# Second-layer attention stage: adding the first MoE's gathered expert rows into the node features

A Trainium2 kernel in raw Bass, reviewed for correctness before it was run.

## The reference

~~~python
import numpy as np
import jax
import jax.numpy as jnp
def _softmax(x, axis=-1):
    return jax.nn.softmax(x, axis=axis)
def _gelu(x):
    return jax.nn.gelu(x, approximate=True)
def _silu(x):
    return jax.nn.silu(x)
def _sigmoid(x):
    return jax.nn.sigmoid(x)
def _layernorm(x, axis=-1, eps=1e-05):
    m = jnp.mean(x, axis=axis, keepdims=True)
    v = jnp.var(x, axis=axis, keepdims=True)
    return (x - m) / jnp.sqrt(v + eps)
def _scatter_add(tgt, idx, src, axis=0):
    return tgt.at[idx].add(src)
def _segment_sum(src, seg, n):
    return jax.ops.segment_sum(src, seg, n)
kernel_name = 'mk_gnn_ffn_d2_gnn_r8_45d8c4'
def setup_inputs(seed: int=0):
    np.random.seed(seed)
    _w = jnp.asarray
    def _rec_inputs():
        import jax
        import jax.numpy as jnp
        _gk = jax.random.key(seed)
        x = -0.0001126 + 1 * jax.random.normal(jax.random.fold_in(_gk, 1), (6250, 256), jnp.float32)
        src = jax.random.randint(jax.random.fold_in(_gk, 2), (100000,), 0, 6250, jnp.int32)
        dst = jnp.minimum((6250 * jax.random.uniform(jax.random.fold_in(_gk, 3), (100000,)) ** 2.0).astype(jnp.int32), 49999)
        _o = jnp.argsort(dst, stable=True)
        src = src[_o]
        dst = dst[_o]
        edge_type_8 = jax.random.randint(jax.random.fold_in(_gk, 12), (100000,), 0, 8, jnp.int32)
        return (x, src, dst, edge_type_8)
    x, src, dst, edge_type_8 = _rec_inputs()
    def _L0_gnn_setup():
        import jax, jax.numpy as jnp
        import numpy as np
        N, E, R, H, D = (3750, 37500, 8, 8, 32)
        IN_F = 256
        NEG_SLOPE = 0.2
        key = jax.random.key(seed)
        k = jax.random.split(key, 6)
        x = jax.random.normal(k[0], (N, IN_F), dtype=jnp.float32)
        W = jax.random.normal(k[1], (R, H * D, IN_F), dtype=jnp.float32) * 0.05
        attn_src = jax.random.normal(k[2], (H, D), dtype=jnp.float32) * 0.1
        attn_dst = jax.random.normal(k[3], (H, D), dtype=jnp.float32) * 0.1
        edge_index = jax.random.randint(k[4], (2, E), 0, N, dtype=jnp.int64) if jax.config.read('jax_enable_x64') else jax.random.randint(k[4], (2, E), 0, N, dtype=jnp.int32)
        edge_type = jax.random.randint(k[5], (E,), 0, R, dtype=edge_index.dtype)
        return dict(x=x, W=W, attn_src=attn_src, attn_dst=attn_dst, edge_index=edge_index, edge_type=edge_type)
    _L0_gnn_all = _L0_gnn_setup()
    _L0_gnn_in = {k: v for k, v in _L0_gnn_all.items() if k in ('W', 'attn_src', 'attn_dst')}
    del _L0_gnn_all
    def _L0_ffn_setup():
        import jax, jax.numpy as jnp
        import numpy as np
        B, K, D = (512, 16, 256)
        E = 32
        H = int(D * 0.25)
        key = jax.random.key(seed)
        ks = jax.random.split(key, 7)
        d_rs = D ** (-0.5)
        h_rs = H ** (-0.5)
        x = jax.random.normal(ks[0], (B, K, D), dtype=jnp.float32)
        router_w = jax.random.uniform(ks[1], (E, D), jnp.float32, -d_rs, d_rs)
        router_b = jax.random.uniform(ks[2], (E,), jnp.float32, -d_rs, d_rs)
        W1 = jax.random.uniform(ks[3], (E, D, H), jnp.float32, -h_rs, h_rs)
        b1 = jax.random.uniform(ks[4], (E, H), jnp.float32, -h_rs, h_rs)
        W2 = jax.random.uniform(ks[5], (E, H, D), jnp.float32, -d_rs, d_rs)
        b2 = jax.random.uniform(ks[6], (E, D), jnp.float32, -d_rs, d_rs)
        return {'x': x, 'router_w': router_w, 'router_b': router_b, 'W1': W1, 'b1': b1, 'W2': W2, 'b2': b2}
    _L0_ffn_all = _L0_ffn_setup()
    _L0_ffn_in = {k: v for k, v in _L0_ffn_all.items() if k in ('router_w', 'router_b', 'W1', 'b1', 'W2', 'b2')}
    del _L0_ffn_all
    def _L1_gnn_setup():
        import jax, jax.numpy as jnp
        import numpy as np
        N, IN_CH, HEADS, OUT_CH, E = (6250, 256, 4, 64, 100000)
        key = jax.random.key(seed)
        k1, k2, k3, k4, k5 = jax.random.split(key, 5)
        x = jax.random.normal(k1, (N, IN_CH), dtype=jnp.float32)
        edge_index = jax.random.randint(k2, (2, E), 0, N, dtype=jnp.int64)
        bw = float(np.sqrt(6.0 / (IN_CH + HEADS * OUT_CH)))
        ba = float(np.sqrt(6.0 / (HEADS + OUT_CH)))
        weight = jax.random.uniform(k3, (IN_CH, HEADS * OUT_CH), jnp.float32, -bw, bw)
        attn_l = jax.random.uniform(k4, (HEADS, OUT_CH), jnp.float32, -ba, ba)
        attn_r = jax.random.uniform(k5, (HEADS, OUT_CH), jnp.float32, -ba, ba)
        return {'x': x, 'edge_index': edge_index, 'weight': weight, 'attn_l': attn_l, 'attn_r': attn_r}
    _L1_gnn_all = _L1_gnn_setup()
    _L1_gnn_in = {k: v for k, v in _L1_gnn_all.items() if k in ('weight', 'attn_l', 'attn_r')}
    del _L1_gnn_all
    def _L1_ffn_setup():
        import jax, jax.numpy as jnp
        import numpy as np
        TOP_K = 2
        LN_EPS = 1e-05
        key = jax.random.key(seed)
        ks = jax.random.split(key, 8)
        B, S, D, E, H = (16, 1024, 256, 8, 1024)
        x = jax.random.normal(ks[0], (B, S, D), dtype=jnp.float32)
        Wr = jax.random.normal(ks[1], (D, E), dtype=jnp.float32) * 0.1
        br = jnp.zeros((E,), dtype=jnp.float32)
        ln_g = jnp.ones((E, D), dtype=jnp.float32)
        ln_b = jnp.zeros((E, D), dtype=jnp.float32)
        W1 = jax.random.normal(ks[2], (E, D, H), dtype=jnp.float32) * (1.0 / np.sqrt(D))
        b1 = jnp.zeros((E, H), dtype=jnp.float32)
        W2 = jax.random.normal(ks[3], (E, H, D), dtype=jnp.float32) * (1.0 / np.sqrt(H))
        b2 = jnp.zeros((E, D), dtype=jnp.float32)
        return {'x': x, 'Wr': Wr, 'br': br, 'ln_g': ln_g, 'ln_b': ln_b, 'W1': W1, 'b1': b1, 'W2': W2, 'b2': b2}
    _L1_ffn_all = _L1_ffn_setup()
    _L1_ffn_in = {k: v for k, v in _L1_ffn_all.items() if k in ('Wr', 'br', 'ln_g', 'ln_b', 'W1', 'b1', 'W2', 'b2')}
    del _L1_ffn_all
    return {'x': x, 'src': src, 'dst': dst, 'edge_type_8': edge_type_8, 'L0_gnn_W': _L0_gnn_in['W'], 'L0_gnn_attn_src': _L0_gnn_in['attn_src'], 'L0_gnn_attn_dst': _L0_gnn_in['attn_dst'], 'L0_ffn_router_w': _L0_ffn_in['router_w'], 'L0_ffn_router_b': _L0_ffn_in['router_b'], 'L0_ffn_W1': _L0_ffn_in['W1'], 'L0_ffn_b1': _L0_ffn_in['b1'], 'L0_ffn_W2': _L0_ffn_in['W2'], 'L0_ffn_b2': _L0_ffn_in['b2'], 'L1_gnn_weight': _L1_gnn_in['weight'], 'L1_gnn_attn_l': _L1_gnn_in['attn_l'], 'L1_gnn_attn_r': _L1_gnn_in['attn_r'], 'L1_ffn_Wr': _L1_ffn_in['Wr'], 'L1_ffn_br': _L1_ffn_in['br'], 'L1_ffn_ln_g': _L1_ffn_in['ln_g'], 'L1_ffn_ln_b': _L1_ffn_in['ln_b'], 'L1_ffn_W1': _L1_ffn_in['W1'], 'L1_ffn_b1': _L1_ffn_in['b1'], 'L1_ffn_W2': _L1_ffn_in['W2'], 'L1_ffn_b2': _L1_ffn_in['b2']}
def reference(x, src, dst, edge_type_8, L0_gnn_W, L0_gnn_attn_src, L0_gnn_attn_dst, L0_ffn_router_w, L0_ffn_router_b, L0_ffn_W1, L0_ffn_b1, L0_ffn_W2, L0_ffn_b2, L1_gnn_weight, L1_gnn_attn_l, L1_gnn_attn_r, L1_ffn_Wr, L1_ffn_br, L1_ffn_ln_g, L1_ffn_ln_b, L1_ffn_W1, L1_ffn_b1, L1_ffn_W2, L1_ffn_b2):
    import jax
    import jax.numpy as jnp
    def _L0_gnn_ref(x, W, attn_src, attn_dst, edge_index, edge_type):
        import jax, jax.numpy as jnp
        import numpy as np
        N, E, R, H, D = (3750, 37500, 8, 8, 32)
        IN_F = 256
        NEG_SLOPE = 0.2
        n = x.shape[0]
        r = W.shape[0]
        h, d = attn_src.shape
        h_all = jnp.einsum('nf,rof->rno', x, W).reshape(r, n, h, d)
        src, dst = (edge_index[0], edge_index[1])
        h_src = h_all[edge_type, src]
        h_dst = h_all[edge_type, dst]
        scores = jnp.einsum('ehd,hd->eh', h_src, attn_src) + jnp.einsum('ehd,hd->eh', h_dst, attn_dst)
        scores = jnp.where(scores > 0, scores, NEG_SLOPE * scores)
        amax = jnp.maximum(jax.ops.segment_max(scores, dst, num_segments=n), 0.0)
        w = jnp.exp(scores - amax[dst])
        denom = jax.ops.segment_sum(w, dst, num_segments=n) + 1e-12
        w = w / denom[dst]
        msg = h_src * w[..., None]
        out = jax.ops.segment_sum(msg, dst, num_segments=n)
        return out.reshape(n, h * d)
    def _L0_ffn_ref(x, router_w, router_b, W1, b1, W2, b2):
        import jax, jax.numpy as jnp
        import numpy as np
        B, K, D = (512, 16, 256)
        E = 32
        H = int(D * 0.25)
        xf = x.reshape(-1, D)
        logits = xf @ router_w.T + router_b
        idx = jnp.argmax(logits, axis=-1)
        w1t = jnp.take(W1, idx, axis=0)
        h = jnp.einsum('nd,ndh->nh', xf, w1t) + jnp.take(b1, idx, axis=0)
        h = jax.nn.relu(h)
        w2t = jnp.take(W2, idx, axis=0)
        out = jnp.einsum('nh,nhd->nd', h, w2t) + jnp.take(b2, idx, axis=0)
        out = jax.nn.relu(out)
        return out.reshape(x.shape)
    def _L1_gnn_ref(x, edge_index, weight, attn_l, attn_r):
        import jax, jax.numpy as jnp
        import numpy as np
        N, IN_CH, HEADS, OUT_CH, E = (6250, 256, 4, 64, 100000)
        heads, out_ch = attn_l.shape
        n = x.shape[0]
        xt = jnp.matmul(x, weight).reshape(-1, heads, out_ch)
        row, col = (edge_index[0], edge_index[1])
        alpha_l = jnp.einsum('ehd,hd->eh', xt[row], attn_l)
        alpha_r = jnp.einsum('ehd,hd->eh', xt[col], attn_r)
        alpha = jax.nn.softmax(jax.nn.leaky_relu(alpha_l + alpha_r, 0.01), axis=1)
        tmp = jnp.einsum('nh,nhd->nd', alpha[:n], xt[col[:n]])
        out = jnp.broadcast_to(tmp[:, None, :], (n, heads, out_ch))
        return out.reshape(n, heads * out_ch)
    def _L1_ffn_ref(x, Wr, br, ln_g, ln_b, W1, b1, W2, b2):
        import jax, jax.numpy as jnp
        import numpy as np
        TOP_K = 2
        LN_EPS = 1e-05
        B, S, D = x.shape
        N = B * S
        xt = x.reshape(N, D)
        logits = xt @ Wr + br
        probs = jax.nn.softmax(logits, axis=-1)
        top_p, top_idx = jax.lax.top_k(probs, TOP_K)
        weights = top_p / top_p.sum(axis=-1, keepdims=True)
        mu = xt.mean(axis=-1, keepdims=True)
        var = ((xt - mu) ** 2).mean(axis=-1, keepdims=True)
        xn = (xt - mu) * jax.lax.rsqrt(var + LN_EPS)
        xe = xn[None, :, :] * ln_g[:, None, :] + ln_b[:, None, :]
        h = jax.nn.gelu(jnp.einsum('end,edh->enh', xe, W1) + b1[:, None, :], approximate=False)
        y = jnp.einsum('enh,ehd->end', h, W2) + b2[:, None, :]
        y_tok = jnp.transpose(y, (1, 0, 2))
        sel = jnp.take_along_axis(y_tok, top_idx[:, :, None], axis=1)
        out = (weights[:, :, None] * sel).sum(axis=1)
        return out.reshape(B, S, D)
    edge_index = jnp.stack([src, dst])
    x = x + _L0_gnn_ref(_layernorm(x, axis=-1), L0_gnn_W, L0_gnn_attn_src, L0_gnn_attn_dst, edge_index, edge_type_8)
    x = x + _L0_ffn_ref(_layernorm(x, axis=-1)[None], L0_ffn_router_w, L0_ffn_router_b, L0_ffn_W1, L0_ffn_b1, L0_ffn_W2, L0_ffn_b2)[0]
    x = x + _L1_gnn_ref(_layernorm(x, axis=-1), edge_index, L1_gnn_weight, L1_gnn_attn_l, L1_gnn_attn_r)
    x = x + _L1_ffn_ref(_layernorm(x, axis=-1)[None], L1_ffn_Wr, L1_ffn_br, L1_ffn_ln_g, L1_ffn_ln_b, L1_ffn_W1, L1_ffn_b1, L1_ffn_W2, L1_ffn_b2)[0]
    return x
_drawn_inputs = setup_inputs
def setup_inputs(seed=0):
    import zlib
    import numpy as np
    out = dict(_drawn_inputs(seed))
    spreads = {'L1_ffn_br': (0.0, 0.1),
     'L1_ffn_ln_g': (1.0, 0.2),
     'L1_ffn_ln_b': (0.0, 0.1),
     'L1_ffn_b1': (0.0, 0.1),
     'L1_ffn_b2': (0.0, 0.1)}
    factors = {}
    for name, (base, spread) in spreads.items():
        noise = np.random.default_rng([zlib.crc32(name.encode()), seed]).standard_normal(out[name].shape)
        drawn = base * np.exp(spread * noise) if base else spread * noise
        out[name] = jnp.asarray(drawn.astype(out[name].dtype))
    for name, factor in factors.items():
        out[name] = (out[name] * factor).astype(out[name].dtype)
    return out
~~~

## The kernel before

This version passed the check below.

Parts that the change does not touch are left out, as marked.

~~~python
import concourse.bass as bass
from concourse import mybir
from contextlib import ExitStack
F32 = mybir.dt.float32
I32 = mybir.dt.int32
F16 = mybir.dt.float16
BF16 = mybir.dt.bfloat16
ALU = mybir.AluOpType
ACT = mybir.ActivationFunctionType
AX = mybir.AxisListType
P = 128
N = 6250
D = 256
DC = D // P
NT = -(-N // P)
TAIL = N - (NT - 1) * P
NPAD = NT * P
E = 100000
R, H0, HD0 = 8, 8, 32
H1, HD1 = 4, 64
E0, F0 = 32, 64
E1, F1 = 8, 1024
EPS = 1e-5
W0 = D + H0
G = 2
GE = G * P
GROUPS0 = (E + NT * (GE - 1)) // GE + 1
SG = 4
STEPS0 = -(-GROUPS0 // SG)
ST = SG * G
WK = P // H0
WS0 = WK // SG
WIN0 = -(-STEPS0 // WS0)
STEPS = WIN0 * WS0
GT = WIN0 * WK
GC = -(-(GT + 1) // P)
RING = 8
LAG = WS0 + 1
K18 = WK + 2
MW = GE + 4
XW = D + 2
NOWHERE = float(1 << 20)
BITS = 64
# ... lines 44 to 72 left out
class Stage:
# ... lines 74 to 82 left out
    def sb(self, name, shape, dt=F32):
        return self.ctx.enter_context(self.nc.sbuf_tensor(f"{self.name}_{name}", shape, dt))
    def banks(self, n=8):
        return [self.ctx.enter_context(self.nc.psum_tensor(f"{self.name}_bank{i}", [P, 512], F32)) for i in range(n)]
    def sem(self, name):
        self.sems.append(self.nc.alloc_semaphore(f"{self.name}_{name}"))
# ... lines 89 to 122 left out
class Norm:
    def __init__(self, nc, s, k, banks, known=None, work=None):
# ... lines 125 to 133 left out
        self.t_ok = Count(s, "xnT_ready", 2)
    def tile_stats(self, v, ch, t0, t1):
        with v.Fori(0, (t1 - t0) // 6) as i:
            for u in range(6):
                self.nc.vector.bn_stats(col(self.k.stats, i * 6 + t0 + u), col(self.k.x, i * 6 + t0 + u)).then_inc(self.dve, 1)
        for t in range(t1 - (t1 - t0) % 6, t1):
            self.nc.vector.bn_stats(col(self.k.stats, t), col(self.k.x, t)).then_inc(self.dve, 1)
        ch.n = ch.n + t1 - t0
        v.wait_ge(self.dve, ch.n)
    def statistics(self, v, ch):
        nc = self.nc
# ... lines 145 to 147 left out
        v.sem_inc(self.var_ok, 1)
        v.wait_ge(self.sd_ok, 1)
        rsqrt_newton(nc, ch, self.rstd[:, :], tmp, var, self.sd[:, :])
        self.xn_ok.start(v)
    def root(self, act):
        act.wait_ge(self.var_ok, 1)
        self.nc.scalar.activation(self.sd[:, :], self.var[:, :], ACT.Sqrt).then_inc(self.sd_ok, 1)
        self.t_ok.start(act)
    def normalise(self, v, t, u):
# ... lines 157 to 204 left out
def relation_rows(nc, a, k):
    with Stage(nc, "rows") as s:
        bank = s.banks()
        norm = Norm(nc, s, k, bank[0:2])
        EP, EL = 125, E // 125
# ... lines 210 to 263 left out
        def _(pool):
# ... lines 265 to 275 left out
            for j in range(2):
                nc.gpsimd.indirect_dma_start(win[:, j, :], None, k.dst_s.rearrange("(e o) -> e o", o=1),
                                             bass.IndirectOffsetOnAxis(pos_i[:, j:j + 1], 0)).then_inc(wins, 16)
            pool.wait_ge(at_ok, 1)
            for c in range(GC):
                nc.gpsimd.indirect_dma_start(g_row[:, c, :], None, k.row_s.rearrange("(e o) -> e o", o=1),
                                             bass.IndirectOffsetOnAxis(at_i[:, c:c + 1], 0)).then_inc(grouped, 16)
                nc.gpsimd.indirect_dma_start(g_dst[:, c, :], None, k.dst_s.rearrange("(e o) -> e o", o=1),
                                             bass.IndirectOffsetOnAxis(at_i[:, c:c + 1], 0)).then_inc(grouped, 16)
            pool.wait_ge(cleared, 7)
            for n in range(WIN0 // MC0):
# ... lines 287 to 308 left out
        def _(sp):
            line = lambda ap: ap.rearrange("(o e) -> o e", o=1)
            def load_x(j):
                t0, t1 = quarter[j], min(quarter[j + 1], NT - 1)
                sp.dma_start(k.x[:, t0:t1, :], a["x"][t0 * P:t1 * P, :].rearrange("(t p) f -> p t f", p=P)).then_inc(loaded[j], 16)
            vectors(sp, 0, "L0_gnn_attn_src")
            for j in range(2):
                sp.dma_start(wn[:, j * R // 2:(j + 1) * R // 2], a["L0_gnn_W"][j * R // 2:(j + 1) * R // 2].rearrange("r (c p) f -> p r c f", p=P)).then_inc(weights[j], 16)
            with nc.allow_non_contiguous_dma(reason="the first edge of each run of 128, attention vectors"):
# ... lines 318 to 329 left out
                sp.wait_ge(cleared, 2)
                sp.dma_start(k.x[0:TAIL, NT - 1, :], a["x"][(NT - 1) * P:N, :]).then_inc(loaded[3], 16)
                sp.wait_ge(cleared, 5)
                sp.dma_start(k.node_tab[0:1, :], ends_f[:, :]).then_inc(node_st, 16)
                stored.start(sp)
                for t in range(NT):
# ... lines 336 to 350 left out
                    if t == 16:
                        sp.wait_ge(node_ok, 1)
                        sp.dma_start(k.node_tab[1:1 + GC * P, :].rearrange("(c p) e -> p c e", p=P), node[:, :, :]).then_inc(node_st, 16)
                        sp.dma_start(k.local_tab.rearrange("(c p) e -> p c e", p=P), local16[:, :, :]).then_inc(node_st, 16)
# ... lines 355 to 366 left out
        def _(act):
# ... lines 368 to 377 left out
            def root(j):
                part = slice(quarter[j], quarter[j + 1])
                act.wait_ge(norm.var_ok, j + 1)
                nc.scalar.activation(norm.sd[:, part], norm.var[:, part], ACT.Sqrt).then_inc(norm.sd_ok, 1)
            root(0)
            norm.t_ok.start(act)
# ... lines 384 to 395 left out
        def _(v):
# ... lines 397 to 404 left out
            v.sem_inc(consts, 1)
            def stats(j):
                v.wait_ge(loaded[j], 16 if j < 3 else 32)
                for t in range(quarter[j], quarter[j + 1]):
                    last = nc.vector.bn_stats(k.stats[:, t, :], k.x[:, t, :])
# ... lines 410 to 414 left out
            def scales(j):
                part = slice(quarter[j], quarter[j + 1])
                v.wait_ge(norm.sd_ok, j + 1)
                rsqrt_newton(nc, ch, norm.rstd[:, part], norm.tmp[:, part], norm.var[:, part], norm.sd[:, part])
            def edge_rows():
# ... lines 420 to 497 left out
            def turn3():
                ch.link(nc.vector.tensor_copy(local16[:, :, :], turned[:, 1, :, :]))
                v.sem_inc(node_ok, 1)
                ch.link(nc.vector.tensor_copy(turned[:, 2, :, :], type_i[:, :, :]))
                v.sem_inc(turn_ok, 1)
            def keep(n, j):
                to = (k.edge_row, k.minus_local, k.type_f)[n]
                v.wait_ge(turn_ps, n * G + j + 1)
                nc.vector.tensor_scalar(to[:, :].rearrange("p (g j) -> p g j", j=G)[:, :, j], bank[7][:, 0:GT], -1.0 if n == 1 else 1.0, None, ALU.mult).then_inc(turn_free, 1)
            def turn5():
                v.wait_ge(block_in, 16)
# ... lines 509 to 527 left out
            turns_at = {1: edge_rows, 2: positions, 3: cuts, 5: block_lines, 7: groups, 9: turn0, 11: turn1, 13: turn2, 15: turn3, 26: first_edges, 28: keep_first, 32: turn5}
            stats_at = {0: (stats, 1), 1: (variance, 1), 3: (scales, 1), 6: (stats, 2), 8: (variance, 2), 10: (scales, 2),
                        12: (stats, 3), 14: (variance, 3), 16: (scales, 3)}
            norm.normalise(v, 0, 0)
            norm.normalise(v, 1, 1)
# ... lines 533 to 607 left out
def attend0(nc, a, k):
    with Stage(nc, "sum") as s:
        bank = s.banks()
        pick_b, side_b, w_b, sum_b = bank[0:2], bank[2], bank[3], bank[4:8]
        DVE, PE = mybir.EngineType.DVE, mybir.EngineType.PE
# ... lines 613 to 622 left out
        S = H0 * K18 + 2
# ... lines 624 to 631 left out
        GAIN = 2 * P + 8
# ... lines 633 to 646 left out
        def _(pool):
# ... lines 648 to 651 left out
            for n in range(STEPS0):
                if n >= RING:
                    pool.wait_ge(summed, (n - RING + 1) * SG)
                for t in range(n * ST, (n + 1) * ST):
                    nc.gpsimd.indirect_dma_start(ring[:, t % (RING * ST), :], None, k.h_tab,
                                                 bass.IndirectOffsetOnAxis(k.edge_row[:, t:t + 1], 0)).then_inc(gathered[n % RING], 16)
        @block.sync
        def _(sp):
# ... lines 660 to 720 left out
        def _(v):
# ... lines 722 to 812 left out
            for n in range(STEPS0 + LAG + 1):
# ... lines 814 to 816 left out
                old = new
                new = unpacked(nc, DVE, k.blocks[0:1, m:m + 1], BITS, SG, NT - 1) if adding else None
                if scoring:
                    relation(n)
# ... lines 821 to 925 left out
def settle(nc, a, k):
    with Stage(nc, "settle") as s:
        CH = 7
        x = s.sb("x", [P, 2, CH, D])
        den = s.sb("denominator", [P, NT, H0])
        cleared, dve, mean_ok, x_ok = (s.sem(n) for n in ("cleared", "dve", "mean_ready", "x_ready"))
        loaded = [s.sem(f"x_loaded{u}") for u in range(2)]
        block = s.block()
        assert NT % CH == 0
        @block.sync
        def _(sp):
            sp.wait_ge(cleared, 1)
            for n in range(NT // CH):
                if n >= 2:
                    sp.wait_ge(x_ok, (n - 1) * CH)
                t0, t1 = n * CH, (n + 1) * CH
                if t1 < NT:
                    sp.dma_start(x[:, n % 2, :, :], a["x"][t0 * P:t1 * P, :].rearrange("(t p) f -> p t f", p=P)).then_inc(loaded[n % 2], 16)
                else:
                    sp.dma_start(x[:, n % 2, 0:CH - 1, :], a["x"][t0 * P:(t1 - 1) * P, :].rearrange("(t p) f -> p t f", p=P)).then_inc(loaded[n % 2], 16)
                    sp.dma_start(x[0:TAIL, n % 2, CH - 1, :], a["x"][(NT - 1) * P:N, :]).then_inc(loaded[n % 2], 16)
        @block.gpsimd
        def _(pool):
            nc.gpsimd.memset(x[:, 0, CH - 1, :], 0.0).then_inc(cleared, 1)
            for t in range(NT):
                n, u = divmod(t, CH)
                if u == 0:
                    pool.wait_ge(loaded[n % 2], 16 * (n // 2 + 1) if t < NT - CH else 16 * (n // 2 + 2))
                pool.wait_ge(mean_ok, t + 1)
                nc.gpsimd.tensor_tensor(k.x[:, t, :], k.x[:, t, :], x[:, n % 2, u, :], ALU.add).then_inc(x_ok, 1)
        @block.vector
        def _(v):
            ch = Chain(v, dve)
            ch.link(nc.vector.tensor_scalar(den[:, :, :], k.acc[:, :, D:W0], 1e-12, None, ALU.add))
            ch.link(nc.vector.reciprocal(den[:, :, :], den[:, :, :]))
# ... lines 961 to 963 left out
            def tile_stats(t):
                v.wait_ge(x_ok, t + 1)
                nc.vector.bn_stats(col(k.stats, t), col(k.x, t))
            for t in range(4):
                finish(t)
# ... lines 969 to 979 left out
class Route:
# ... lines 981 to 986 left out
    def work_in(self, s, bank):
        experts, top, self.bank = self.K, self.top, bank
        K, T = experts, self.tiles
# ... lines 990 to 1002 left out
        self.iotas, self.picked, self.counted = s.sem("route_iotas"), s.sem("picked"), s.sem("counted")
        self.per = NT * K // 4 if NT * K > 512 else NT * K
        self.chunks = NT * K // self.per
        assert self.per <= 512 and self.chunks * self.per == NT * K
# ... lines 1007 to 1022 left out
    def vector(self, v, ch):
        nc, K = self.nc, self.K
        v.wait_ge(self.iotas, 1)
        self.choose(v, ch)
        ch.link(nc.vector.tensor_scalar(self.valid[:, :], self.k.col[:, :], float(TAIL), None, ALU.is_lt))
        ch.link(nc.vector.tensor_copy(self.mask[:, :, :], self.pick[0][:, :, :]))
        for j in range(1, self.top):
# ... lines 1030 to 1057 left out
        T = self.tiles
# ... lines 1059 to 1072 left out
def moe0(nc, a, k):
    with Stage(nc, "moe0") as s:
# ... lines 1075 to 1079 left out
        T = route.tiles
# ... lines 1081 to 1096 left out
        def _(pool):
            route.pool()
            for t in range(NT):
                u, m = t % 4, P if t < NT - 1 else TAIL
                pool.wait_ge(row_ok, t + 1)
                nc.gpsimd.indirect_dma_start(k.xs0, bass.IndirectOffsetOnAxis(k.rows0[0:m, t:t + 1], 0), xi[0:m, u, :], None).then_inc(scattered[u], 16)
            for u in range(4):
                pool.wait_ge(scattered[u], 16 * ((NT - u + 3) // 4))
# ... lines 1105 to 1109 left out
        def _(sp):
# ... lines 1111 to 1119 left out
            def save(i, u):
                y_ok.done(sp, i * 4 + u)
                sp.dma_start(rows(k.ys0, (i * 4 + u) * P, P), y[:, u, :]).then_inc(out_ok.sems[u], 16)
            turns(sp, T, 4, save)
            out_ok.all(sp, T)
# ... lines 1125 to 1146 left out
        def _(v):
            ch = Chain(v, norm.dve)
            ch.link(nc.vector.memset(hid[:, :, :], 0.0))
            norm.statistics(v, ch)
# ... lines 1151 to 1159 left out
            route.vector(v, ch)
            ch.link(nc.vector.tensor_copy(k.rows0[:, :], route.place[0][:, :]))
            v.sem_inc(route_ok, 1)
            def send(i, u):
# ... lines 1164 to 1171 left out
            with v.Fori(0, T // 4) as i:
                e = registers(nc, mybir.EngineType.DVE, route.expert[0:1, bass.ds(i * 4, 4)], E0 - 1)
                for u in range(4):
                    h_ps.done(v, i * 4 + u)
# ... lines 1176 to 1181 left out
        def _(pe):
# ... lines 1183 to 1187 left out
            norm.t_ps.start(pe)
            lg_ps.start(pe)
            def product(t, u):
                norm.t_ok.done(pe, t)
                lg_ok.slot(pe, t)
                for c in range(DC):
                    last = nc.tensor.matmul(bank[2 + u][:, 0:E0], norm.xT[:, u, c * P:(c + 1) * P], rw[:, c, :], start=(c == 0), stop=(c == DC - 1))
                last.then_inc(lg_ps.sem, 1)
            norm.feed(pe, product)
            route.tensor(pe)
            pe.wait_ge(route_ok, 1)
            pe.wait_ge(loaded, 5 * 16)
            for n in (x_ps, h_ps, ht_ps, y_ps):
                n.start(pe)
            def turn(i, u):
                pe.wait_ge(tile_in[u], (i + 1) * 16)
                for c in range(DC):
                    last = nc.tensor.transpose(bank[2 * u + 1][:, D + c * P:D + (c + 1) * P], xi[:, u, c * P:(c + 1) * P], k.ident[:, :])
                last.then_inc(x_ps.sem, 1)
            for u in range(4):
                turn(0, u)
            with pe.Fori(0, T // 4) as i:
                e = registers(nc, mybir.EngineType.PE, route.expert[0:1, bass.ds(i * 4, 4)], E0 - 1)
                for u in range(4):
                    x_ok.done(pe, i * 4 + u)
                    for c in range(DC):
                        last = nc.tensor.matmul(bank[2 * u][:, 0:F0], xT[:, u, c * P:(c + 1) * P], col(w1[:, c], e[u]),
                                                start=(c == 0), stop=(c == DC - 1))
                    last.then_inc(h_ps.sem, 1)
                for u in range(4):
                    y_add.slot(pe, i * 4 + u)
                    turn(i + 1, u)
                for u in range(4):
                    h_ok.done(pe, i * 4 + u)
                    nc.tensor.transpose(bank[2 * u][:, 3 * P:4 * P], hid[:, u, :], k.ident[:, :]).then_inc(ht_ps.sem, 1)
                for u in range(4):
                    ht_ok.done(pe, i * 4 + u)
                    x_ok.done(pe, i * 4 + 4 + u)
                    nc.tensor.matmul(bank[2 * u + 1][:, 0:D], hT[:, u, :], col(w2, e[u]), start=True, stop=True).then_inc(y_ps.sem, 1)
def attend1(nc, a, k):
    with Stage(nc, "gnn1") as s:
        bank = s.banks()
        CH, SLOTS, SETS = 7, 8, 4
        CHUNKS, GROUPS = NT // CH, NT // 4
        mean, rstd, var, sd, tmp = (s.sb(n, [P, NT]) for n in ("mean", "rstd", "var", "sd", "tmp"))
        y = s.sb("expert_rows", [P, SLOTS, D])
        xn, xT = s.sb("xn", [P, 2, D]), s.sb("xnT", [P, 2, D])
        W = D + 2 * H1
        w, wT = s.sb("w", [P, DC, W]), s.sb("wT", [P, DC, D])
        ablk = s.sb("attn_blocks", [P, DC, 2 * H1])
        g = s.sb("rows_out", [P, SLOTS, W])
        got, left = s.sb("gathered", [P, SETS, 4, W]), s.sb("row_half", [P, SETS, 4, H1])
        al, ex = s.sb("alpha", [P, 4, H1]), s.sb("exp", [P, 4, H1])
        mx, sm, prod, red = s.sb("max", [P, 4]), s.sb("sum", [P, 4]), s.sb("products", [P, 4, H1, HD1]), s.sb("reduced", [P, 4, HD1])
        loaded, cleared, wt_ps, wt_ok, v_ps, v_ok = (s.sem(n) for n in ("weights_loaded", "cleared", "wT_in_psum", "wT_ready", "v_in_psum", "v_ready"))
        brought = [s.sem(f"expert_rows_gathered{u}") for u in range(SLOTS)]
        node_ok, stat_ok, var_ok, sd_ok, dve = (s.sem(n) for n in ("x_summed", "stats_ready", "var_ready", "sd_ready", "dve"))
        xn_ok, t_ps, t_ok, xt_ps = (s.sem(n) for n in ("xn_ready", "xnT_in_psum", "xnT_ready", "products_in_psum"))
        g_ok, stored = s.sem("rows_ready"), [s.sem(f"rows_stored{u}") for u in range(SLOTS)]
        tables = s.sem("tables_written")
        arrived = [s.sem(f"arrived{g}") for g in range(SETS)]
        used, al_ok, ex_ok, x_ok = s.sem("gathered_used"), s.sem("alpha_ready"), s.sem("exp_ready"), s.sem("x_ready")
        assert NT % CH == 0 and NT % 4 == 1
        size = lambda n: 4 if n < GROUPS else 1
        block = s.block()
        @block.gpsimd
        def _(pool):
            nc.gpsimd.memset(ablk[:, :, :], 0.0).then_inc(cleared, 1)
            for t in range(NT):
                m = P if t < NT - 1 else TAIL
                if t >= SLOTS:
                    pool.wait_ge(node_ok, t - SLOTS + 1)
                nc.gpsimd.indirect_dma_start(y[0:m, t % SLOTS, :], None, k.ys0, bass.IndirectOffsetOnAxis(k.rows0[0:m, t:t + 1], 0)).then_inc(brought[t % SLOTS], 16)
            pool.wait_ge(tables, 1)
            for n in range(GROUPS + 1):
                if n >= SETS:
                    pool.wait_ge(used, n - SETS + 1)
                for u in range(size(n)):
                    t = n * 4 + u
                    nc.gpsimd.indirect_dma_start(got[:, n % SETS, u, :], None, k.g_tab, bass.IndirectOffsetOnAxis(k.dst_i[:, t:t + 1], 0)).then_inc(arrived[n % SETS], 16)
                    nc.gpsimd.indirect_dma_start(left[:, n % SETS, u, :], None, k.l_tab, bass.IndirectOffsetOnAxis(k.src_i[:, t:t + 1], 0)).then_inc(arrived[n % SETS], 16)
        @block.sync
        def _(sp):
            sp.dma_start(w[:, :, 0:D], a["L1_gnn_weight"].rearrange("(c p) o -> p c o", p=P)).then_inc(loaded, 16)
            sp.wait_ge(cleared, 1)
            with nc.allow_non_contiguous_dma(reason="short vectors onto partitions"):
                for j, name in enumerate(("L1_gnn_attn_r", "L1_gnn_attn_l")):
                    for h in range(H1):
                        p0 = h * HD1 % P
                        sp.dma_start(ablk[p0:p0 + HD1, h * HD1 // P, j * H1 + h:j * H1 + h + 1],
                                     a[name][h:h + 1, :].rearrange("a b -> b a")).then_inc(loaded, 16)
            for t in range(NT):
                sp.wait_ge(g_ok, t + 1)
                sp.dma_start(k.g_tab[t * P:(t + 1) * P, :], g[:, t % SLOTS, :]).then_inc(stored[t % SLOTS], 16)
                sp.dma_start(k.l_tab[t * P:(t + 1) * P, :], g[:, t % SLOTS, D + H1:W]).then_inc(stored[t % SLOTS], 16)
            for u in range(SLOTS):
                sp.wait_ge(stored[u], 32 * ((NT - u + SLOTS - 1) // SLOTS))
            sp.sem_inc(tables, 1)
        @block.scalar
        def _(act):
            def root(c):
                part = slice(c * CH, (c + 1) * CH)
                act.wait_ge(var_ok, c + 1)
                nc.scalar.activation(sd[:, part], var[:, part], ACT.Sqrt).then_inc(sd_ok, 1)
            def keep(t):
                act.wait_ge(t_ps, t + 1)
                if t >= 2:
                    act.wait_ge(xt_ps, t - 1)
                nc.scalar.activation(xT[:, t % 2, :], bank[t % 2][:, 0:D], ACT.Copy).then_inc(t_ok, 1)
            def emit(t):
                act.wait_ge(xt_ps, t + 1)
                if t >= SLOTS:
                    act.wait_ge(stored[t % SLOTS], 32 * (t // SLOTS))
                nc.scalar.activation(g[:, t % SLOTS, :], bank[2 + t % 2][:, 0:W], ACT.Copy).then_inc(g_ok, 1)
            for c in range(CHUNKS):
                root(c)
                keep(c * CH)
                for t in range(c * CH, (c + 1) * CH):
                    if t + 1 < (c + 1) * CH:
                        keep(t + 1)
                    emit(t)
            for n in range(GROUPS + 1):
                act.wait_ge(al_ok, n + 1)
                nc.scalar.activation(ex[:, 0:size(n), :], al[:, 0:size(n), :], ACT.Exp).then_inc(ex_ok, 1)
        @block.vector
        def _(v):
            ch = Chain(v, dve)
            def add(t):
                v.wait_ge(brought[t % SLOTS], 16 * (t // SLOTS + 1))
                m = P if t < NT - 1 else TAIL
                nc.vector.tensor_tensor(k.x[0:m, t, :], k.x[0:m, t, :], y[0:m, t % SLOTS, :], ALU.add).then_inc(node_ok, 1)
            def stats(t):
                v.wait_ge(node_ok, t + 1)
                nc.vector.bn_stats(k.stats[:, t, :], k.x[:, t, :]).then_inc(stat_ok, 1)
            def variance(c):
                part = slice(c * CH, (c + 1) * CH)
                v.wait_ge(stat_ok, (c + 1) * CH)
                moments(nc, ch, *(k.stats[:, part, i] for i in (1, 2, 4, 5)), mean[:, part], var[:, part], tmp[:, part])
                v.sem_inc(var_ok, 1)
            def scales(c):
                part = slice(c * CH, (c + 1) * CH)
                v.wait_ge(sd_ok, c + 1)
                rsqrt_newton(nc, ch, rstd[:, part], tmp[:, part], var[:, part], sd[:, part])
            def normalise(t):
                if t >= 2:
                    v.wait_ge(t_ps, t - 1)
                nc.vector.tensor_scalar(xn[:, t % 2, :], k.x[:, t, :], mean[:, t:t + 1], rstd[:, t:t + 1], ALU.subtract, ALU.mult).then_inc(xn_ok, 1)
            add(0)
            for t in range(1, CH):
                add(t)
                stats(t - 1)
            stats(CH - 1)
            variance(0)
            v.wait_ge(wt_ps, 1)
            nc.vector.tensor_copy(wT[:, :, :], bank[4][:, :].rearrange("p (c f) -> p c f", c=DC)).then_inc(wt_ok, 1)
            v.wait_ge(v_ps, 1)
            nc.vector.tensor_copy(w[:, :, D:W], bank[5][:, 0:DC * 2 * H1].rearrange("p (c j) -> p c j", c=DC)).then_inc(v_ok, 1)
            for c in range(CHUNKS):
                more = c + 1 < CHUNKS
                t0, t1 = c * CH, (c + 1) * CH
                if more:
                    add(t1)
                    add(t1 + 1)
                scales(c)
                for j in range(CH):
                    normalise(t0 + j)
                    if more:
                        if j + 2 < CH:
                            add(t1 + j + 2)
                        stats(t1 + j)
                if more:
                    variance(c + 1)
            def attend(n):
                p, m = n % SETS, size(n)
                v.wait_ge(arrived[p], 32 * (4 * (n // SETS) + m))
                a4, g4 = al[:, 0:m, :], got[:, p, 0:m, :]
                b = lambda t, w: t.rearrange("p (u o) -> p u o", o=1).broadcast_to([P, m, w])
                ch.link(nc.vector.tensor_tensor(a4, left[:, p, 0:m, :], g4[:, :, D:D + H1], ALU.add))
                ch.link(nc.vector.scalar_tensor_tensor(a4, a4, 0.01, a4, ALU.mult, ALU.max))
                ch.link(nc.vector.reduce_max(mx[:, 0:m], a4, AX.X))
                nc.vector.tensor_tensor(a4, a4, b(mx[:, 0:m], H1), ALU.subtract).then_inc(al_ok, 1)
                if n:
                    tile_stats(n - 1)
                v.wait_ge(ex_ok, n + 1)
                nc.vector.tensor_tensor(prod[:, 0:m], g4[:, :, 0:D].rearrange("p u (h d) -> p u h d", h=H1),
                                        ex[:, 0:m, :].rearrange("p u (h o) -> p u h o", o=1).broadcast_to([P, m, H1, HD1]), ALU.mult).then_inc(used, 1)
                ch.link(nc.vector.reduce_sum(sm[:, 0:m], ex[:, 0:m, :], AX.X))
                ch.link(nc.vector.reciprocal(mx[:, 0:m], sm[:, 0:m]))
                v.wait_ge(used, n + 1)
                ch.link(nc.vector.reduce_sum(red[:, 0:m, :], prod[:, 0:m].rearrange("p u h d -> p u d h"), AX.X))
                ch.link(nc.vector.tensor_tensor(red[:, 0:m, :], red[:, 0:m, :], b(mx[:, 0:m], HD1), ALU.mult))
                x4 = k.x[:, n * 4:n * 4 + m, :].rearrange("p u (h d) -> p u h d", h=H1)
                nc.vector.tensor_tensor(x4, x4, red[:, 0:m, :].rearrange("p u (o d) -> p u o d", o=1).broadcast_to([P, m, H1, HD1]), ALU.add).then_inc(x_ok, 1)
            def tile_stats(n):
                v.wait_ge(x_ok, n + 1)
                for t in range(n * 4, n * 4 + size(n)):
                    nc.vector.bn_stats(k.stats[:, t, :], k.x[:, t, :])
            for n in range(GROUPS + 1):
                attend(n)
            tile_stats(GROUPS)
        @block.tensor
        def _(pe):
            pe.wait_ge(loaded, 16 * (1 + 2 * H1))
            for oc in range(DC):
                for fc in range(DC):
                    last = nc.tensor.transpose(bank[4][:, oc * D + fc * P:oc * D + (fc + 1) * P], w[:, fc, oc * P:(oc + 1) * P], k.ident[:, :])
            last.then_inc(wt_ps, 1)
            pe.wait_ge(wt_ok, 1)
            for fc in range(DC):
                for oc in range(DC):
                    last = nc.tensor.matmul(bank[5][:, fc * 2 * H1:(fc + 1) * 2 * H1], wT[:, oc, fc * P:(fc + 1) * P], ablk[:, oc, :],
                                            start=(oc == 0), stop=(oc == DC - 1))
            last.then_inc(v_ps, 1)
            pe.wait_ge(v_ok, 1)
# ... lines 1402 to 1415 left out
            for c in range(CHUNKS):
                turn(c * CH)
                for t in range(c * CH, (c + 1) * CH):
                    if t + 1 < (c + 1) * CH:
                        turn(t + 1)
                    product(t)
B1 = 2 * P
SPARE = 2 + route_tiles(E1, 2, B1) % 2
T1 = route_tiles(E1, 2, B1) + route_tiles(E1, 2, B1) % 2
MC = F1 // P
XS, WS, HS = 64.0, 256.0, 64.0
def route1(nc, a, k):
    with Stage(nc, "route1") as s:
# ... lines 1429 to 1444 left out
        def _(pool):
            route.pool()
            def scatter(i, u):
                t = i * 4 + u
                m = P if not isinstance(t, int) or t < NT - 1 else TAIL
                for j in range(2):
                    pool.wait_ge((row_ok, twin_ok)[j], t + 1)
                    pool.sem_inc(begun, 1)
                    nc.gpsimd.indirect_dma_start(k.xs1, bass.IndirectOffsetOnAxis(ids[0:m, u, j:j + 1], 0), out[0:m, u, j, :], None).then_inc(scattered[u], 16)
            rounds(pool, NT, 4, scatter)
            for u in range(4):
                pool.wait_ge(scattered[u], 32 * ((NT - u + 3) // 4))
        @block.sync
        def _(sp):
            sp.dma_start(wr[:, :, :], a["L1_ffn_Wr"].rearrange("(c p) e -> p c e", p=P)).then_inc(loaded, 16)
            sp.dma_start(br[:, :], a["L1_ffn_br"].rearrange("(o e) -> o e", o=1).broadcast_to([P, E1])).then_inc(loaded, 16)
            sp.dma_start(a["out"][0:(NT - 1) * P, :].rearrange("(t p) f -> p t f", p=P), k.x[:, 0:NT - 1, :]).then_inc(saved, 16)
            sp.dma_start(a["out"][(NT - 1) * P:N, :], k.x[0:TAIL, NT - 1, :]).then_inc(saved, 16)
            sp.wait_ge(saved, 32)
        @block.scalar
# ... lines 1465 to 1476 left out
        def _(v):
            ch = Chain(v, norm.dve)
            norm.statistics(v, ch)
            v.wait_ge(loaded, 32)
# ... lines 1481 to 1531 left out
def experts1(nc, a, k):
    with Stage(nc, "moe1") as s:
        bank = s.banks()
        Q = MC // 2
# ... lines 1536 to 1551 left out
        tile_in, summed = [s.sem(f"tile_loaded{u}") for u in range(2)], s.sem("rows_summed")
        tag_ok, node_ok, scaled, sent = Count(s, "tags_ready", 2), Count(s, "nodes_ready", 2), Count(s, "y_scaled", 2), Count(s, "y_sent", 2)
        x_ps, xe_ok, xs_ok, y_ps, y_ok = (Count(s, n, 2) for n in (
            "x_in_psum", "xe_ready", "x_split", "y_in_psum", "y_ready"))
        h_ps, hg_ok, hs_ok = Count(s, "hidden_in_psum", Q), Count(s, "hidden_ready", Q), Count(s, "hidden_split", Q)
        xhi_ok, hhi_ok = Count(s, "x_high", 2), Count(s, "hidden_high", Q)
        PIECES = 2 * E1
# ... lines 1559 to 1576 left out
        def _(pool):
# ... lines 1578 to 1583 left out
            def scatter(n):
                if n:
                    pool.wait_ge(summed, 32 * n)
                    pool.sem_inc(sent.sem, 1)
                node_ok.done(pool, n)
                scaled.done(pool, n)
                for h in range(2):
                    nc.gpsimd.indirect_dma_start(a["out"], bass.IndirectOffsetOnAxis(to_node[:, n % 2, h:h + 1], 0), y[:, n % 2, h, :], None,
                                                 bounds_check=N - 1, oob_is_err=False, compute_op=ALU.add).then_inc(summed, 16)
            for n in range(T1 + 2):
# ... lines 1594 to 1600 left out
        def _(act):
# ... lines 1602 to 1610 left out
            def scale(t, u):
                node_ok.done(act, t)
                y_ok.done(act, t)
                for h in range(2):
# ... lines 1615 to 1635 left out
            with act.Fori(0, T1 // 2) as i:
                e = registers(nc, SC, route.expert[0:1, bass.ds(i * 2, 4)], E1 - 1)
                for u in range(2):
                    turn(i * 2 + 2 + u, u, e[2 + u])
# ... lines 1640 to 1644 left out
        def _(v):
# ... lines 1646 to 1651 left out
            for n in range(PIECES):
                to, m, _ = part(n)
                high_ok.done(v, n)
                nc.vector.scalar_tensor_tensor(to[1], stage[:, n % 3, :].rearrange("p (c h) -> p c h", c=m), WS, to[0], ALU.mult, ALU.subtract).then_inc(low_ok.sem, 1)
            for n in (xs_ok, xhi_ok, hs_ok, hhi_ok, y_ok, tag_ok, node_ok):
                n.start(v)
            def target(t, u):
# ... lines 1659 to 1661 left out
                nc.vector.tensor_copy(to_node[:, u, :], tags[:, u, :, 0])
                nc.vector.tensor_copy(share[:, u, :], tags[:, u, :, 1]).then_inc(node_ok.sem, 1)
            def keep_tags(t, u):
                node_ok.slot(v, t)
                nc.vector.tensor_copy(tags[:, u, :, :], xi[:, u, :, D:XW]).then_inc(tag_ok.sem, 1)
            def split_x(t, u):
# ... lines 1668 to 1690 left out
            with v.Fori(0, T1 // 2) as i:
                e = registers(nc, DVE, route.expert[0:1, bass.ds(i * 2, 2)], E1 - 1)
                for u in range(2):
                    target(i * 2 + u, u)
# ... lines 1695 to 1698 left out
        def _(pe):
# ... lines 1700 to 1717 left out
            def up(t, u, e):
                xs_ok.done(pe, t)
                for q in range(Q):
                    hg_ok.slot(pe, Q * t + q)
                    for m in range(2):
                        for n, (pw, px) in enumerate(passes):
                            for c in range(DC):
                                last = nc.tensor.matmul(bank[q][:, m * B1:(m + 1) * B1], w1[pw][:, c, bass.ds(e * F1 + (2 * q + m) * P, P)], xh[px][:, u, c, :],
                                                        start=(n == 0 and c == 0), stop=(n == 2 and c == DC - 1))
                    last.then_inc(h_ps.sem, 1)
            def down(t, u, e):
                y_ok.slot(pe, t)
                hs_ok.done(pe, Q * t + Q - 1)
                for h in range(2):
                    for m in range(MC):
                        for n, (pw, ph) in enumerate(passes):
                            last = nc.tensor.matmul(bank[6 + u][:, h * D:(h + 1) * D], hh[ph][:, u, m, h * P:(h + 1) * P], w2[pw][:, m, bass.ds(e * D, D)],
                                                    start=(m == 0 and n == 0), stop=(m == MC - 1 and n == 2))
                last.then_inc(y_ps.sem, 1)
# ... lines 1737 to 1741 left out
            with pe.Fori(0, T1 // 2) as i:
                e = registers(nc, PE, route.expert[0:1, bass.ds(i * 2, 3)], E1 - 1)
                for u in range(2):
                    turn(i + 1, u)
# ... lines 1746 to 1749 left out
def build(nc, a):
    k = Kept()
    k.row_s = nc.dram_tensor("row_line", [E + 2 * GE], I32).ap()
    k.dst_s = nc.dram_tensor("dst_line", [E + 2 * GE], I32).ap()
    k.first_s = nc.dram_tensor("first_dst", [E // P], I32).ap()
    k.block_tab = nc.dram_tensor("block_tab", [GC * P], F32).ap()
    k.local_tab = nc.dram_tensor("local_tab", [GC * P, GE], BF16).ap()
    k.node_tab = nc.dram_tensor("node_tab", [1 + GC * P, GE], F32).ap()
    k.mask_tab = nc.dram_tensor("mask_tab", [WIN0, P, 3, MW], F32).ap()
    k.gate_tab = nc.dram_tensor("gate_tab", [WIN0, 4, H0, K18], F32).ap()
    k.h_tab = nc.dram_tensor("h_tab", [NPAD * R, W0], F32).ap()
    per0, per1 = -(-(route_tiles(E0, 1) + 4) // NT), -(-(T1 + 2) * B1 // (NT * P))
    k.xs0 = nc.dram_tensor("sorted0", [per0 * NT * P, D], F32).ap()
    k.ys0 = nc.dram_tensor("results0", [route_tiles(E0, 1) * P, D], F32).ap()
    k.xs1 = nc.dram_tensor("sorted1", [per1 * NT * P, XW], F32).ap()
    k.g_tab = nc.dram_tensor("g_tab", [NPAD, D + 2 * H1], F32).ap()
    k.l_tab = nc.dram_tensor("l_tab", [NPAD, H1], F32).ap()
    k.sorted = [(k.xs0, per0), (k.xs1, per1)]
    with Stage(nc, "all") as s:
# ... lines 1769 to 1772 left out
        with Stage(nc, "nodes") as n:
            k.acc, k.stats = n.sb("acc", [P, NT, W0]), n.sb("stats", [P, NT, 6])
            k.x = k.acc[:, :, 0:D]
            k.rows0 = n.sb("rows0", [P, NT], I32)
            k.dst_i, k.src_i = n.sb("dst_i", [P, NT], I32), n.sb("src_i", [P, NT], I32)
            with Stage(nc, "gnn0") as g:
# ... lines 1779 to 1789 left out
_INS = ["x", "src", "dst", "edge_type_8", "L0_gnn_W", "L0_gnn_attn_src", "L0_gnn_attn_dst", "L0_ffn_router_w",
# ... lines 1791 to 1793 left out
def kernel(**inputs):
# ... lines 1795 to 1800 left out
    for name in _INS:
        array = _np.ascontiguousarray(inputs[name])
        arrays[f"in_{name}_dram"] = array
        aps[name] = nc.dram_tensor(f"in_{name}_dram", array.shape, _mybir.dt.from_np(array.dtype), kind="ExternalInput").ap()
    aps["out"] = nc.dram_tensor("out_0_dram", (N, D), F32, kind="ExternalOutput").ap()
# ... lines 1806 to 1809 left out
~~~

## The change

The first MoE's results have to be gathered back to node order and added to the residual `k.x` before the second layer's norm. The new version lets the GpSimd indirect gather accumulate straight into `k.x` with `compute_op=ALU.add`. That removes the staging buffer `y`, 49 Vector additions and the slot handshake `node_ok`. The Vector engine then waits on the gather's own semaphore and goes directly to `bn_stats`.

~~~diff
--- before.py
+++ after.py
@@ -1229,9 +1229,8 @@
         bank = s.banks()
         CH, SLOTS, SETS = 7, 8, 4
         CHUNKS, GROUPS = NT // CH, NT // 4
         mean, rstd, var, sd, tmp = (s.sb(n, [P, NT]) for n in ("mean", "rstd", "var", "sd", "tmp"))
-        y = s.sb("expert_rows", [P, SLOTS, D])
         xn, xT = s.sb("xn", [P, 2, D]), s.sb("xnT", [P, 2, D])
         W = D + 2 * H1
         w, wT = s.sb("w", [P, DC, W]), s.sb("wT", [P, DC, D])
         ablk = s.sb("attn_blocks", [P, DC, 2 * H1])
@@ -1240,9 +1239,9 @@
         al, ex = s.sb("alpha", [P, 4, H1]), s.sb("exp", [P, 4, H1])
         mx, sm, prod, red = s.sb("max", [P, 4]), s.sb("sum", [P, 4]), s.sb("products", [P, 4, H1, HD1]), s.sb("reduced", [P, 4, HD1])
         loaded, cleared, wt_ps, wt_ok, v_ps, v_ok = (s.sem(n) for n in ("weights_loaded", "cleared", "wT_in_psum", "wT_ready", "v_in_psum", "v_ready"))
         brought = [s.sem(f"expert_rows_gathered{u}") for u in range(SLOTS)]
-        node_ok, stat_ok, var_ok, sd_ok, dve = (s.sem(n) for n in ("x_summed", "stats_ready", "var_ready", "sd_ready", "dve"))
+        stat_ok, var_ok, sd_ok, dve = (s.sem(n) for n in ("stats_ready", "var_ready", "sd_ready", "dve"))
         xn_ok, t_ps, t_ok, xt_ps = (s.sem(n) for n in ("xn_ready", "xnT_in_psum", "xnT_ready", "products_in_psum"))
         g_ok, stored = s.sem("rows_ready"), [s.sem(f"rows_stored{u}") for u in range(SLOTS)]
         tables = s.sem("tables_written")
         arrived = [s.sem(f"arrived{g}") for g in range(SETS)]
@@ -1254,11 +1253,10 @@
         def _(pool):
             nc.gpsimd.memset(ablk[:, :, :], 0.0).then_inc(cleared, 1)
             for t in range(NT):
                 m = P if t < NT - 1 else TAIL
-                if t >= SLOTS:
-                    pool.wait_ge(node_ok, t - SLOTS + 1)
-                nc.gpsimd.indirect_dma_start(y[0:m, t % SLOTS, :], None, k.ys0, bass.IndirectOffsetOnAxis(k.rows0[0:m, t:t + 1], 0)).then_inc(brought[t % SLOTS], 16)
+                nc.gpsimd.indirect_dma_start(k.x[0:m, t, :], None, k.ys0, bass.IndirectOffsetOnAxis(k.rows0[0:m, t:t + 1], 0),
+                                             compute_op=ALU.add).then_inc(brought[t % SLOTS], 16)
             pool.wait_ge(tables, 1)
             for n in range(GROUPS + 1):
                 if n >= SETS:
                     pool.wait_ge(used, n - SETS + 1)
@@ -1311,14 +1309,10 @@
                 nc.scalar.activation(ex[:, 0:size(n), :], al[:, 0:size(n), :], ACT.Exp).then_inc(ex_ok, 1)
         @block.vector
         def _(v):
             ch = Chain(v, dve)
-            def add(t):
+            def stats(t):
                 v.wait_ge(brought[t % SLOTS], 16 * (t // SLOTS + 1))
-                m = P if t < NT - 1 else TAIL
-                nc.vector.tensor_tensor(k.x[0:m, t, :], k.x[0:m, t, :], y[0:m, t % SLOTS, :], ALU.add).then_inc(node_ok, 1)
-            def stats(t):
-                v.wait_ge(node_ok, t + 1)
                 nc.vector.bn_stats(k.stats[:, t, :], k.x[:, t, :]).then_inc(stat_ok, 1)
             def variance(c):
                 part = slice(c * CH, (c + 1) * CH)
                 v.wait_ge(stat_ok, (c + 1) * CH)
@@ -1331,30 +1325,22 @@
             def normalise(t):
                 if t >= 2:
                     v.wait_ge(t_ps, t - 1)
                 nc.vector.tensor_scalar(xn[:, t % 2, :], k.x[:, t, :], mean[:, t:t + 1], rstd[:, t:t + 1], ALU.subtract, ALU.mult).then_inc(xn_ok, 1)
-            add(0)
-            for t in range(1, CH):
-                add(t)
-                stats(t - 1)
-            stats(CH - 1)
+            for t in range(CH):
+                stats(t)
             variance(0)
             v.wait_ge(wt_ps, 1)
             nc.vector.tensor_copy(wT[:, :, :], bank[4][:, :].rearrange("p (c f) -> p c f", c=DC)).then_inc(wt_ok, 1)
             v.wait_ge(v_ps, 1)
             nc.vector.tensor_copy(w[:, :, D:W], bank[5][:, 0:DC * 2 * H1].rearrange("p (c j) -> p c j", c=DC)).then_inc(v_ok, 1)
             for c in range(CHUNKS):
                 more = c + 1 < CHUNKS
                 t0, t1 = c * CH, (c + 1) * CH
-                if more:
-                    add(t1)
-                    add(t1 + 1)
                 scales(c)
                 for j in range(CH):
                     normalise(t0 + j)
                     if more:
-                        if j + 2 < CH:
-                            add(t1 + j + 2)
                         stats(t1 + j)
                 if more:
                     variance(c + 1)
             def attend(n):
~~~

## The check

The check is the build for the chip, then a run in the instruction-level simulator with its race detector on. The run must end, and the outputs must be finite and agree with the reference within bounds. The ways it can end:

A. it passes
B. a data race: two accesses to the same memory (SBUF, PSUM or DRAM) that nothing orders, a PSUM bank conflict among them
C. a semaphore race: a wait that different increments can meet, or an increment or clear that is not ordered with a wait and can change what the wait sees
D. deadlock or hang: instructions wait on each other for ever, whether the build finds the cycle, the simulator stops, or the run times out
E. NaN or inf turns up in an output or on the way
F. wrong values: finite, but they differ from the reference by more than the check allows
G. a read of memory that was never written or still holds another tile's data, or an access out of bounds
H. the build refuses the kernel: no space, an operand or instruction that the hardware rules do not allow, or a check of the builder such as low-precision accumulation
I. the chip stops the program with an error

## The review, before the run

**Gather completion against `stats`.** This is the place that deserves the least trust.

Pool now issues 49 transfers in a row. Each ends in `.then_inc(brought[t % SLOTS], 16)`, with `SLOTS = 8`. The loop contains no wait, and Pool's first wait is `pool.wait_ge(tables, 1)` after it.

Before the change, `pool.wait_ge(node_ok, t - SLOTS + 1)` held transfer t until Vector had added tile t-8. To add that tile, Vector had already waited for its gather. That line protected the slot in `y`, and it also kept each `brought[u]` to one transfer in flight. It was removed together with `y`.

- `brought[0]` serves t = 0, 8, …, 48: seven transfers, 112 in total. Each of the other seven semaphores serves six transfers, 96 in total.
- `stats(t)` does `v.wait_ge(brought[t % SLOTS], 16 * (t // SLOTS + 1))`. For t = 0 that is 16.
- Transfers 0 and 8 may both be running. Twelve increments from transfer 0 and four from transfer 8 also make 16.
- The wait would then pass while some partitions of tile 0 have not been accumulated. `bn_stats`, and later `normalise`, would read the old residual.

The Trainium skill's page on DMA says that a transfer counts its engines one by one, and that two transfers in flight on one semaphore can pass a wait early. It asks for one semaphore per in-flight slot. It also says that sharing a queue or an engine does not order transfers, so the common Pool queue does not help.

For t = 41…48 the wait equals the semaphore's whole total (96, or 112 at t = 48), so those waits are exact. The waits for t = 0…40 are ambiguous. No other wait holds Pool back: `stat_ok`, `t_ps` and `xn_ok` do not reach it during these gathers.

These places in the visible rest of the kernel keep a later transfer from meeting an earlier wait:
- `loaded[j]` in `relation_rows` has one semaphore per quarter.
- `gathered[n % RING]` reuse is gated by `summed`, and `arrived[n % SETS]` reuse by `used`.
- The accumulating scatter in `experts1` waits `summed, 32 * n` before its next pair.

**Data overlap in `k.x`.** Each accumulate targets its own `k.x[0:m, t, :]`, so no two of them touch the same bytes. The addition of `red` into `x4` in `attend` follows all 49 `stats`. By then every `brought[u]` has reached its full total, so that write is ordered after every accumulate. The exposed accesses are the early `bn_stats` and `normalise` reads.

**Source and indices.** `k.ys0` and `k.rows0` are used exactly as before. They come from the earlier stage, whose `moe0` stores are drained by `out_ok.all(sp, T)`. Nothing in the change weakens that.

**Hardware rules.** An accumulating DMA must be issued from GpSimd, and it is. The dtype is fp32 on both sides, so there is no cast. The kernel already uses `compute_op=ALU.add` in `experts1`, but there as a scatter into DRAM. Here it is a gather into SBUF. The skill's DMA page speaks of accumulating destinations in SBUF, so refusal is a small risk.

**Shapes and tail.** `m = TAIL = 106` on the last tile, on both destination and index, as before. Row 264 steps of `acc` with 256 used columns are unchanged. Rows 106…127 keep their old contents, as before.

**Removed names.** In the lines shown, every use of `y` and `node_ok` in this stage is gone.

**Deadlock.** The change only removes waits. Every `brought` target is reached, and `stat_ok` still counts to 49 against `(c + 1) * CH`. 49 outstanding gathers are fewer than the 64 that `attend0` allows with `RING * ST`.

**Numerics.** The sum is the same fp32 x + y, once per element. In a run whose transfers happen to finish in order, the values would be right. The fault would then show only to a check of ordering.

**Chances.** A 13%, B 9%, C 69%, D 1%, E 0%, F 2%, G 1%, H 5%, I 0%.

Forecast: C.

## The result

The version failed with a semaphore race.

~~~text
SemaphoreRace: DVE (I-27954) waits for semaphore $106 gnn1_expert_rows_gathered0 >= 16, which can be met by Pool (I-27008) (incremented it to 16) and also by Pool (I-27032) (incremented it to 32): on hardware the wait may pass after either.
~~~

## The repair

A later version passed the same check. Against the failing version:

~~~diff
--- before.py
+++ after.py
@@ -1248,18 +1248,20 @@
         used, al_ok, ex_ok, x_ok = s.sem("gathered_used"), s.sem("alpha_ready"), s.sem("exp_ready"), s.sem("x_ready")
         assert NT % CH == 0 and NT % 4 == 1
         size = lambda n: 4 if n < GROUPS else 1
         block = s.block()
         @block.gpsimd
         def _(pool):
             nc.gpsimd.memset(ablk[:, :, :], 0.0).then_inc(cleared, 1)
             for t in range(NT):
                 m = P if t < NT - 1 else TAIL
+                if t >= SLOTS:
+                    pool.wait_ge(stat_ok, t - SLOTS + 1)
                 nc.gpsimd.indirect_dma_start(k.x[0:m, t, :], None, k.ys0, bass.IndirectOffsetOnAxis(k.rows0[0:m, t:t + 1], 0),
                                              compute_op=ALU.add).then_inc(brought[t % SLOTS], 16)
             pool.wait_ge(tables, 1)
             for n in range(GROUPS + 1):
                 if n >= SETS:
                     pool.wait_ge(used, n - SETS + 1)
                 for u in range(size(n)):
                     t = n * 4 + u
                     nc.gpsimd.indirect_dma_start(got[:, n % SETS, u, :], None, k.g_tab, bass.IndirectOffsetOnAxis(k.dst_i[:, t:t + 1], 0)).then_inc(arrived[n % SETS], 16)
~~~

## Why

**The lines.** Pool issues 49 accumulating gathers, one per tile. They share eight semaphores through `.then_inc(brought[t % SLOTS], 16)`, with `SLOTS = 8`. The failing version has no wait between those gathers. The change had removed `pool.wait_ge(node_ok, t - SLOTS + 1)` together with the staging buffer `y`.

Vector consumes them in `stats(t)` with `v.wait_ge(brought[t % SLOTS], 16 * (t // SLOTS + 1))`.

**The arithmetic.** `brought[0]` serves t = 0, 8, 16, 24, 32, 40 and 48. Its first transfer brings it to 16 and its second to 32. The only wait on it with threshold 16 is `stats(0)`.

The message reads: "waits for semaphore $106 gnn1_expert_rows_gathered0 >= 16, which can be met by Pool (I-27008) (incremented it to 16) and also by Pool (I-27032) (incremented it to 32)". Counted this way, the waiter is `stats(0)`, and the two increments belong to t = 0 and t = 8.

Nothing orders gather 8 after that wait. Pool's next wait is `pool.wait_ge(tables, 1)`, after all 49 gathers. Both gathers can therefore be in flight when Vector tests for 16.

The same shape holds for every t from 0 to 40. Only t = 41 to 48 wait for a semaphore's whole total, which is 96, or 112 for `brought[0]`. The tool reported the first case.

**What the removed line had done.** In the version before the change, for t >= 8, Pool could not issue gather t until Vector had finished `add(t - 8)`. That add had itself waited for gather t - 8. The line protected a slot of `y`, and it also kept each `brought` semaphore to one gather in flight. Accumulating into `k.x` ended the first need but not the second.

**The repair.** Two lines were added: `if t >= SLOTS:` and `pool.wait_ge(stat_ok, t - SLOTS + 1)`.

- `stat_ok` is incremented once by the `bn_stats` of each `stats(t)`, in tile order on Vector.
- It reaches t - 7 only when `stats(t - 8)` has finished.
- `stats(t - 8)` runs after its wait on the same `brought` semaphore has passed.

So when gather t is issued, the previous gather on its semaphore has landed and its wait is over. Gather 8, for example, waits for `stat_ok >= 1`, which follows `stats(0)`. Each threshold can then be met by one gather only.

This is a cure. It restores an ordering between the engines, so no partly landed tile can pass the wait.

Those two lines are the whole difference between the failing and the passing version. The accumulate into SBUF with `compute_op=ALU.add`, the removal of `y` and the shortened Vector loop all stayed. They are therefore not the fault, and the build and the simulator accept them.

**Not settled.** The result gives only this report, so whether the failing version's numbers would have agreed in the simulator is not shown. One semaphore per tile would also separate the gathers; that variant is not run.

## On a chip

Yes, it could do harm on a chip: the Trainium skill's DMA page says the engines of a transfer count up one by one, so two gathers in flight on one semaphore can reach 16 before the first has landed, and it reports stale data seen on trn2 from this pattern. By the code, `bn_stats` could then take statistics of a tile whose expert rows are only partly added, and `normalise` would use them. No chip run of this kernel is shown.

## The review in hindsight

The review was right, and its forecast of C at 69% matches the result. The deciding step was asking what else the deleted wait had done: "That line protected the slot in `y`, and it also kept each `brought[u]` to one transfer in flight."

It then counted the transfers per semaphore and worked out tile 0 against tile 8 at threshold 16, which is the pair in the tool's message. It also separated the exact waits (t = 41…48) from the ambiguous ones (t = 0…40).

It weighed the data side separately. It found that the accumulates never touch the same bytes and that only the early reads of `k.x` are exposed. That analysis is sound. Its doubt about the accumulate into SBUF, kept inside the 5% for H, is closed by the later version, which passed with that instruction unchanged.

## What to carry to other kernels

When a change removes a staging buffer, list every ordering that the buffer's slot wait gave before deleting the wait. It may also have kept each DMA semaphore to one transfer in flight. For every semaphore in a rotating set, check for each wait that any transfer beyond the count it waits for is issued only after that wait has passed, or after its issuer has itself waited for all the transfers that the wait counts; the transfers sharing a queue does not give this. A wait for a semaphore's whole total leaves no later transfer that could help to meet it; a wait for a partial count is where this check is needed.
